# DLRM top tower: embedding gathers, pairwise dot products, three-layer MLP

A Trainium2 kernel in raw Bass, and a series of changes to it. Each change is traced through the code, then its result is given.

The kernel walks the batch in tiles of 128 samples; 27 embedding tables give `F` = 27, `NQ` = 7 quads and `CI` = 7. Pool gathers rows into a ring, PE transposes them into `tp_ps`, and ACT and DVE split them into a high and a low part in `e`; the embedding weights are split the same way from a staging ring. PE forms the pair products by `gram` in two halves of `gram_ps`, ACT and DVE sum them into `y` and move them into `x_full`, and `embeddings_h1` and `pairs_h1` accumulate the first layer, which `layer2` and `layer3` finish. Several names share bytes: `stage_y`, `y` and `h1`; `stage_a` and `x_full`; `gram_ps`, `h1T_ps`, `h2T_ps` and `y_ps`. Counting semaphores order the engines; the Trainium skill, page "PSUM — Partial Sum Buffer", states that ScalarE and VectorE queues are strict FIFO and that matmuls complete in program order.

## The kernel

This version passes the check below.

~~~python
import concourse.bass as bass
from concourse import mybir
from contextlib import ExitStack
def dlrm_tower(nc, dense_ctx, ids, tables, W_top1, b_top1, W_top2, b_top2, W_top3, y_out):
    f32, f32r, i32 = mybir.dt.float32, mybir.dt.float32r, mybir.dt.int32
    ALU = mybir.AluOpType
    ACT = mybir.ActivationFunctionType
    P = 128
    B, F = ids.shape
    D = tables[0].shape[1]
    CTX = dense_ctx.shape[1]
    H1, H2 = W_top2.shape
    NT = B // P
    QF = 4
    NQ = -(-F // QF)
    RING = 14
    SPG = 4
    ROWS = P // SPG
    NG = P // SPG
    GP = 8
    PG = NG // GP
    FM = F + F % 2
    GM = SPG * FM
    GSTEP = 256
    CI = -(-(F + 1) // 4)
    CTX_AT = 3 * ROWS
    PER_DMA = 2
    STAGE_A, STAGE_Y = 10, 6
    STAGE = STAGE_A + STAGE_Y
    PAIR0 = F * D
    CTX0 = PAIR0 + F * (F - 1) // 2
    HC = H1 // P
    MC = H2 // P
    assert B == NT * P and D == P and CTX < ROWS and H1 == 512 and H2 == 256 and F == 4 * CI - 1 and F <= ROWS
    assert STAGE_Y * H1 <= NG * GM
    def pair_row(f):
        return PAIR0 + f * (F - 1) - f * (f - 1) // 2
    def place(f):
        return divmod(f, CI)
    def quad_features(q):
        return range(QF * q, min(QF * q + QF, F))
    ctx = ExitStack()
    with ctx:
        sizes = [("w_hi", F * H1), ("w_lo", F * H1), ("e", 2 * P * ROWS), ("wp", 2 * CI * H1), ("x", 2 * CI * P),
                 ("y", NG * GM), ("stage_a", STAGE_A * H1), ("w2", HC * H2), ("rows", RING * D), ("ident", P),
                 ("ids_sb", NT * F), ("ctx_sb", NT * CTX), ("b2", 8), ("w3", 8)]
        home, end = {}, -(-nc.sbuf_base // 32) * 32
        for name, n in sizes:
            home[name] = end
            end += -(-4 * n // 32) * 32
        def sb(name, shape, dt, at=None):
            return nc.alloc_sbuf_tensor_at(name, shape, dt, offset=home[name] if at is None else at)
        def sem(name):
            return ctx.enter_context(nc.semaphore(name))
        w_hi = sb("w_hi", [P, F, H1], f32r)
        w_lo = sb("w_lo", [P, F, H1], f32r)
        e = sb("e", [P, 2, P, ROWS], f32r)
        wp = sb("wp", [P, 2, CI, H1], f32r)
        w_pairs = sb("w_pairs", [P, CI, H1], f32, at=home["wp"] + 4 * CI * H1)
        x = sb("x", [P, 2, CI, P], f32r)
        x_hi, x_lo = x[:, 0, :, :], x[:, 1, :, :]
        y = sb("y", [P, NG * GM], f32)
        y_groups = y[:, :].rearrange("p (g m) -> p g m", m=GM)
        h1 = y[:, 0:H1]
        stage_y = y[:, 0:STAGE_Y * H1].rearrange("p (s n) -> p s n", n=H1)
        stage_a = sb("stage_a", [P, STAGE_A * H1], f32)
        x_full = stage_a[:, 0:CI * P].rearrange("p (c b) -> p c b", c=CI)
        h1T = stage_a[:, 2 * H1:3 * H1].rearrange("p (c b) -> p c b", c=HC)
        h2T = stage_a[:, 3 * H1:3 * H1 + MC * P].rearrange("p (m b) -> p m b", m=MC)
        y_row = stage_a[0:1, 4 * H1:4 * H1 + P]
        stage_s = stage_a[:, :].rearrange("p (s n) -> p s n", n=H1)
        w2 = sb("w2", [P, HC, H2], f32)
        rows = sb("rows", [P, RING, D], f32)
        ident = sb("ident", [P, P], f32)
        ids_sb = sb("ids_sb", [P, NT, F], i32)
        ctx_sb = sb("ctx_sb", [P, NT, CTX], f32)
        b2 = sb("b2", [P, MC], f32)
        w3 = sb("w3", [P, MC], f32)
        h1_ps = [ctx.enter_context(nc.psum_tensor(f"h1_ps{i}", [P, H1], f32)) for i in range(2)]
        tp_ps = [ctx.enter_context(nc.psum_tensor(f"tp_ps{i}", [P, QF, P], f32)) for i in range(2)]
        gram_ps = ctx.enter_context(nc.psum_tensor("gram_ps", [P, 4 * 512], f32))
        h1T_ps = [gram_ps[:, 512 * i:512 * i + HC // 2 * P] for i in range(2)]
        h2T_ps = [gram_ps[:, 512 * m:512 * m + P] for m in range(MC)]
        y_ps = gram_ps[0:1, 512 * MC:512 * MC + P]
        ids0_loaded = sem("ids0_loaded")
        ids_loaded = sem("ids_loaded")
        ctx_loaded = sem("ctx_loaded")
        ident_zeroed = sem("ident_zeroed")
        ident_ready = sem("ident_ready")
        pads_ready = sem("pads_ready")
        rows_landed = [sem(f"rows_landed{i}") for i in range(RING)]
        w_landed = [sem(f"w_landed{i}") for i in range(STAGE // PER_DMA)]
        pairs_zeroed = sem("pairs_zeroed")
        pairs_loaded = sem("pairs_loaded")
        w_hi_ready = sem("w_hi_ready")
        w_lo_ready = sem("w_lo_ready")
        small_loaded = sem("small_loaded")
        transposed = sem("transposed")
        e_hi_ready = sem("e_hi_ready")
        e_lo_ready = sem("e_lo_ready")
        gram_done = sem("gram_done")
        e_used = sem("e_used")
        half_a_ready = sem("half_a_ready")
        y_sum_ready = sem("y_sum_ready")
        x_zeroed = sem("x_zeroed")
        x_act_moved = sem("x_act_moved")
        x_dve_moved = sem("x_dve_moved")
        x_hi_ready = sem("x_hi_ready")
        x_lo_ready = sem("x_lo_ready")
        wp_hi_ready = sem("wp_hi_ready")
        wp_lo_ready = sem("wp_lo_ready")
        h1_done = sem("h1_done")
        h1_ready = sem("h1_ready")
        h1_transposed = sem("h1_transposed")
        h1T_dve_ready = sem("h1T_dve_ready")
        h1T_act_ready = sem("h1T_act_ready")
        h2_done = sem("h2_done")
        h2_act_ready = sem("h2_act_ready")
        h2_dve_ready = sem("h2_dve_ready")
        y_done = sem("y_done")
        y_ready = sem("y_ready")
        y_stored = sem("y_stored")
        def features(part, f0, f1):
            return e[:, part, :, f0:f1].rearrange("p b f -> p f b")
        def stage(c, n=1):
            s = c % STAGE
            return stage_s[:, s:s + n, :] if s < STAGE_A else stage_y[:, s - STAGE_A:s - STAGE_A + n, :]
        def w_sem(c):
            return w_landed[c % STAGE // PER_DMA]
        def w_count(c):
            return 16 * (c // STAGE + 1)
        def gram_view(part, b):
            banks = gram_ps[:, part % 2 * PG * GSTEP:(part % 2 + 1) * PG * GSTEP]
            return banks.rearrange("p (g m) -> p g m", m=GSTEP)[:, :, b * GM:(b + 1) * GM]
        def moves(half, s):
            gs = slice(half * NG // 2, (half + 1) * NG // 2)
            for q in range(4):
                n = min(CI, F - CI * q)
                to = x_full[ROWS * q:ROWS * q + F, 0:n, :].rearrange("p c (g s) -> p c g s", s=SPG)
                at = s * FM + CI * q
                yield to[:, :, gs, s], y_groups[ROWS * s:ROWS * s + F, gs, at:at + n].rearrange("p g c -> p c g")
        def pair_weight_loads():
            for f in range(F - 1):
                q, c = place(f)
                yield w_pairs[ROWS * q + f + 1:ROWS * q + F, c, :], W_top1[pair_row(f):pair_row(f) + F - 1 - f, :]
            for q in range(4):
                f = 0
                while f < min(CI * (q + 1), F) - 1:
                    g0, g1 = max(CI * q, f + 1), min(CI * (q + 1), F)
                    c = place(g0)[1]
                    at = pair_row(f) + g0 - f - 1
                    if f + 1 < g0 and f + 2 < CI * q + 1:
                        step = pair_row(f + 1) - pair_row(f) - 1
                        src = W_top1[at:at + 2 * step, :].rearrange("(a c) n -> a c n", a=2)[:, 0:g1 - g0, :]
                        yield w_pairs[ROWS * q + f:ROWS * q + f + 2, c:c + g1 - g0, :], src
                        f += 2
                    else:
                        src = W_top1[at:at + g1 - g0, :].rearrange("(a c) n -> a c n", a=1)
                        yield w_pairs[ROWS * q + f:ROWS * q + f + 1, c:c + g1 - g0, :], src
                        f += 1
            yield w_pairs[CTX_AT:CTX_AT + CTX, CI - 1, :], W_top1[CTX0:CTX0 + CTX, :]
            yield w_pairs[CTX_AT + CTX:CTX_AT + CTX + 1, CI - 1, :], b_top1.rearrange("(a n) -> a n", a=1)
        X_RUNS = [(P, 0, 3), (P, 3, CI - 1), (CTX_AT, CI - 1, CI)]
        NR = len(X_RUNS)
        def run_of(part, run):
            partitions, c0, c1 = run
            return part[0:partitions, c0:c1, :]
        N_PAIR_LOADS = len(list(pair_weight_loads()))
        block = ctx.enter_context(nc.Block())
        @block.sync
        def _(sp):
            ids_v = ids.rearrange("(t p) f -> p t f", p=P)
            sp.dma_start(ids_sb[:, 0, :], ids_v[:, 0, :]).then_inc(ids0_loaded, 16)
            for c in range(0, F, PER_DMA):
                n = min(PER_DMA, F - c)
                if c >= STAGE:
                    sp.wait_ge(w_lo_ready, c + n - STAGE)
                if c >= 6:
                    sp.wait_ge(rows_landed[(c - 6) % RING], 16 * ((c - 6) // RING + 1))
                sp.dma_start(stage(c, n),
                             W_top1[c * D:(c + n) * D, :].rearrange("(c p) n -> p c n", p=P)).then_inc(w_sem(c), 16)
                if c == 0:
                    sp.dma_start(ids_sb[:, 1:NT, :], ids_v[:, 1:NT, :]).then_inc(ids_loaded, 16)
                    sp.dma_start(ctx_sb[:, :, :], dense_ctx.rearrange("(t p) f -> p t f", p=P)).then_inc(ctx_loaded, 16)
            sp.wait_ge(pairs_zeroed, 1)
            for dst, src in pair_weight_loads():
                sp.dma_start(dst, src).then_inc(pairs_loaded, 16)
            sp.dma_start(w2[:, :, :], W_top2.rearrange("(c p) n -> p c n", p=P)).then_inc(small_loaded, 16)
            sp.dma_start(b2[:, :], b_top2.rearrange("(m p) -> p m", p=P),
                         allow_slow_non_contiguous=True).then_inc(small_loaded, 16)
            sp.dma_start(w3[:, :], W_top3.rearrange("(m p) o -> p (m o)", p=P),
                         allow_slow_non_contiguous=True).then_inc(small_loaded, 16)
            for t in range(NT):
                sp.wait_ge(y_ready, t + 1)
                sp.dma_start(y_out[t * P:(t + 1) * P, :].rearrange("p o -> o p"), y_row).then_inc(y_stored, 16)
            sp.wait_ge(y_stored, 16 * NT)
        @block.gpsimd
        def _(pool):
            nc.gpsimd.memset(ident[:, :], 0.0).then_inc(ident_zeroed, 1)
            pool.wait_ge(ident_zeroed, 1)
            nc.gpsimd.affine_select(out=ident[:, :], in_=ident[:, :], compare_op=ALU.not_equal, fill=1.0,
                                    base=0, pattern=[[-1, P]], channel_multiplier=1).then_inc(ident_ready, 1)
            for k in range(NT * NQ):
                t, q = divmod(k, NQ)
                if k == 0:
                    pool.wait_ge(ids0_loaded, 16)
                if k == NQ:
                    pool.wait_ge(ids_loaded, 16)
                for f in quad_features(q):
                    n = t * F + f
                    if n >= RING:
                        old_t, old_f = divmod(n - RING, F)
                        pool.wait_ge(transposed, old_t * NQ + old_f // QF + 1)
                    nc.gpsimd.indirect_dma_start(
                        rows[:, n % RING, :], None, tables[f],
                        bass.IndirectOffsetOnAxis(ids_sb[:, t, f:f + 1], 0)).then_inc(rows_landed[n % RING], 16)
        @block.scalar
        def _(act):
            def split_w(c):
                act.wait_ge(w_sem(c), w_count(c))
                nc.scalar.activation(w_hi[:, c, :], stage(c)[:, 0, :], ACT.Copy).then_inc(w_hi_ready, 1)
            def split_e(t, q):
                k = t * NQ + q
                fs = quad_features(q)
                if q == 0 and t >= 1:
                    act.wait_ge(e_used, NQ * t)
                    act.wait_ge(gram_done, GP * t)
                act.wait_ge(transposed, k + 1)
                last = nc.scalar.activation(features(0, fs[0], fs[-1] + 1), tp_ps[k % 2][:, 0:len(fs), :], ACT.Copy)
                if q == NQ - 1:
                    if t == 0:
                        act.wait_ge(pads_ready, 3)
                    else:
                        act.wait_ge(h1_done, t)
                    last = nc.scalar.activation(x_hi[CTX_AT:CTX_AT + CTX, CI - 1, :],
                                                tp_ps[k % 2][0:CTX, QF - 1, :], ACT.Copy)
                last.then_inc(e_hi_ready, 1)
            def half_a(t, part):
                act.wait_ge(gram_done, GP * t + part + 1)
                if part == 0 and t == 0:
                    act.wait_ge(w_lo_ready, F)
                if part == 0 and t >= 1:
                    act.wait_ge(h1_transposed, 2 * t)
                nc.scalar.activation(y_groups[:, part * PG:(part + 1) * PG, :], gram_view(part, 0), ACT.Copy,
                                     scale=0.5).then_inc(half_a_ready, 1)
            def move_x(t, half, s):
                act.wait_ge(y_sum_ready, GP * t + GP // 2 * (half + 1))
                if t == 0:
                    act.wait_ge(x_zeroed, 1)
                if t >= 1:
                    act.wait_ge(x_lo_ready, NR * t)
                for dst, src in moves(half, s):
                    last = nc.scalar.activation(dst, src, ACT.Copy)
                if half == 1 and s == 1:
                    last.then_inc(x_act_moved, 1)
            def split_x(t):
                act.wait_ge(x_act_moved, t + 1)
                act.wait_ge(x_dve_moved, t + 1)
                if t >= 1:
                    act.wait_ge(h1_done, t)
                for run in X_RUNS:
                    nc.scalar.activation(run_of(x_hi, run), run_of(x_full, run), ACT.Copy).then_inc(x_hi_ready, 1)
            def split_wp():
                act.wait_ge(pairs_loaded, 16 * N_PAIR_LOADS)
                for c in range(CI):
                    nc.scalar.activation(wp[:, 0, c, :], w_pairs[:, c, :], ACT.Copy).then_inc(wp_hi_ready, 1)
            def relu_h1(t):
                act.wait_ge(h1_done, t + 1)
                for half in range(2):
                    cols = slice(half * H1 // 2, (half + 1) * H1 // 2)
                    nc.scalar.activation(h1[:, cols], h1_ps[t % 2][:, cols], ACT.Relu).then_inc(h1_ready, 1)
            def copy_h1T(t):
                act.wait_ge(h1_transposed, 2 * t + 2)
                nc.scalar.activation(h1T[:, HC // 2:HC, :].rearrange("p c b -> p (c b)"), h1T_ps[1],
                                     ACT.Copy).then_inc(h1T_act_ready, 1)
            def relu_h2(t):
                act.wait_ge(h2_done, MC * t + 1)
                nc.scalar.activation(h2T[:, 0, :], h2T_ps[0], ACT.Relu, bias=b2[:, 0:1]).then_inc(h2_act_ready, 1)
            def sums(t, first, end):
                for part in range(first, end):
                    half_a(t, part)
            for q in range(NQ):
                for c in quad_features(q):
                    split_w(c)
                split_e(0, q)
            for t in range(1, NT):
                u = t - 1
                sums(u, 0, GP)
                split_e(t, 0)
                if u >= 1:
                    relu_h2(u - 1)
                split_e(t, 1)
                move_x(u, 0, 0)
                move_x(u, 0, 1)
                split_e(t, 2)
                move_x(u, 1, 0)
                move_x(u, 1, 1)
                split_x(u)
                split_e(t, 3)
                if t == 1:
                    split_wp()
                split_e(t, 4)
                relu_h1(u)
                split_e(t, 5)
                copy_h1T(u)
                if t == NT - 1:
                    relu_h2(u)
                split_e(t, 6)
            u = NT - 1
            sums(u, 0, 5)
            move_x(u, 0, 0)
            sums(u, 5, 6)
            move_x(u, 0, 1)
            sums(u, 6, 8)
            move_x(u, 1, 0)
            move_x(u, 1, 1)
            split_x(u)
            relu_h1(u)
            copy_h1T(u)
            relu_h2(u)
        @block.vector
        def _(dve):
            def split_w(c):
                dve.wait_ge(w_hi_ready, c + 1)
                nc.vector.tensor_tensor(w_lo[:, c, :], stage(c)[:, 0, :], w_hi[:, c, :],
                                        ALU.subtract).then_inc(w_lo_ready, 1)
            def split_e(t, q):
                k = t * NQ + q
                fs = quad_features(q)
                dve.wait_ge(e_hi_ready, k + 1)
                last = nc.vector.tensor_tensor(features(1, fs[0], fs[-1] + 1), tp_ps[k % 2][:, 0:len(fs), :],
                                               features(0, fs[0], fs[-1] + 1), ALU.subtract)
                if q == NQ - 1:
                    last = nc.vector.tensor_tensor(x_lo[CTX_AT:CTX_AT + CTX, CI - 1, :],
                                                   tp_ps[k % 2][0:CTX, QF - 1, :],
                                                   x_hi[CTX_AT:CTX_AT + CTX, CI - 1, :], ALU.subtract)
                last.then_inc(e_lo_ready, 1)
            def add_b(t, part):
                dve.wait_ge(half_a_ready, GP * t + part + 1)
                sums = y_groups[:, part * PG:(part + 1) * PG, :]
                nc.vector.tensor_tensor(sums, sums, gram_view(part, 1), ALU.add).then_inc(y_sum_ready, 1)
            def move_x(t, half, s):
                dve.wait_ge(y_sum_ready, GP * t + GP // 2 * (half + 1))
                dve.wait_ge(x_zeroed, 1)
                if t >= 1:
                    dve.wait_ge(x_lo_ready, NR * t)
                for dst, src in moves(half, s):
                    last = nc.vector.tensor_copy(dst, src)
                if half == 1 and s == 3:
                    last.then_inc(x_dve_moved, 1)
            def split_x(t):
                for i, run in enumerate(X_RUNS):
                    dve.wait_ge(x_hi_ready, NR * t + i + 1)
                    nc.vector.tensor_tensor(run_of(x_lo, run), run_of(x_full, run), run_of(x_hi, run),
                                            ALU.subtract).then_inc(x_lo_ready, 1)
            def split_wp():
                for c in range(CI):
                    dve.wait_ge(wp_hi_ready, c + 1)
                    nc.vector.tensor_tensor(wp[:, 1, c, :], w_pairs[:, c, :], wp[:, 0, c, :],
                                            ALU.subtract).then_inc(wp_lo_ready, 1)
            def copy_h1T(t):
                dve.wait_ge(h1_transposed, 2 * t + 1)
                nc.vector.tensor_copy(h1T[:, 0:HC // 2, :].rearrange("p c b -> p (c b)"),
                                      h1T_ps[0]).then_inc(h1T_dve_ready, 1)
            def relu_h2(t):
                dve.wait_ge(h2_done, MC * t + 2)
                nc.vector.tensor_scalar(h2T[:, 1, :], h2T_ps[1], b2[:, 1:2], 0.0, ALU.add,
                                        ALU.max).then_inc(h2_dve_ready, 1)
            def copy_y(t):
                dve.wait_ge(y_done, t + 1)
                if t >= 1:
                    dve.wait_ge(y_stored, 16 * t)
                nc.vector.tensor_copy(y_row, y_ps).then_inc(y_ready, 1)
            def sums(t, first, end):
                for part in range(first, end):
                    add_b(t, part)
            nc.vector.memset(w_pairs[:, :, :], 0.0).then_inc(pairs_zeroed, 1)
            nc.vector.memset(x_hi[CTX_AT:P, CI - 1, :].bitcast(f32), 1.0).then_inc(pads_ready, 1)
            nc.vector.memset(x_lo[CTX_AT:P, CI - 1, :].bitcast(f32), 0.0).then_inc(pads_ready, 1)
            nc.vector.memset(e[:, :, :, F:ROWS].bitcast(f32), 0.0).then_inc(pads_ready, 1)
            for q in range(NQ):
                for c in quad_features(q):
                    split_w(c)
                split_e(0, q)
            dve.wait_ge(w_lo_ready, F)
            nc.vector.memset(x_full, 0.0).then_inc(x_zeroed, 1)
            for t in range(1, NT):
                u = t - 1
                sums(u, 0, GP)
                split_e(t, 0)
                if u >= 1:
                    relu_h2(u - 1)
                split_e(t, 1)
                if u >= 1:
                    copy_y(u - 1)
                move_x(u, 0, 2)
                move_x(u, 0, 3)
                split_e(t, 2)
                move_x(u, 1, 2)
                move_x(u, 1, 3)
                split_x(u)
                split_e(t, 3)
                if t == 1:
                    split_wp()
                split_e(t, 4)
                split_e(t, 5)
                copy_h1T(u)
                if t == NT - 1:
                    relu_h2(u)
                    copy_y(u)
                split_e(t, 6)
            u = NT - 1
            sums(u, 0, 5)
            move_x(u, 0, 2)
            sums(u, 5, 6)
            move_x(u, 0, 3)
            sums(u, 6, 8)
            move_x(u, 1, 2)
            move_x(u, 1, 3)
            split_x(u)
            copy_h1T(u)
            relu_h2(u)
            copy_y(u)
        @block.tensor
        def _(pe):
            def transposes(t, q):
                k = t * NQ + q
                if k == 0:
                    pe.wait_ge(ident_ready, 1)
                if k >= 2:
                    pe.wait_ge(e_lo_ready, k - 1)
                for i, f in enumerate(quad_features(q)):
                    n = t * F + f
                    pe.wait_ge(rows_landed[n % RING], 16 * (n // RING + 1))
                    last = nc.tensor.transpose(tp_ps[k % 2][:, i, :], rows[:, n % RING, :], ident[:, :])
                if q == NQ - 1:
                    if t == 0:
                        pe.wait_ge(ctx_loaded, 16)
                    last = nc.tensor.transpose(tp_ps[k % 2][0:CTX, QF - 1, :], ctx_sb[:, t, :], ident[:, :])
                last.then_inc(transposed, 1)
            def embeddings_h1(t, q, first=0, end=QF):
                if q == 0 and first == 0 and t >= 2:
                    pe.wait_ge(h1_ready, 2 * (t - 1))
                pe.wait_ge(e_lo_ready, t * NQ + q + 1)
                for f in quad_features(q)[first:end]:
                    if t == 0:
                        pe.wait_ge(w_lo_ready, f + 1)
                    out, hi, lo = h1_ps[t % 2][:, :], features(0, f, f + 1)[:, 0, :], features(1, f, f + 1)[:, 0, :]
                    nc.tensor.matmul(out, hi, w_hi[:, f, :], start=f == 0, stop=False)
                    nc.tensor.matmul(out, hi, w_lo[:, f, :], start=False, stop=False)
                    last = nc.tensor.matmul(out, lo, w_hi[:, f, :], start=False, stop=False)
                    if f == quad_features(q)[-1]:
                        last.then_inc(e_used, 1)
            def gram(t, part):
                if part == 0:
                    pe.wait_ge(e_lo_ready, (t + 1) * NQ)
                    if t == 0:
                        pe.wait_ge(pads_ready, 3)
                    if t >= 1:
                        pe.wait_ge(h1T_dve_ready, t)
                        pe.wait_ge(h1T_act_ready, t)
                    if t == NT - 1:
                        pe.wait_ge(y_ready, t)
                    elif t >= 2:
                        pe.wait_ge(y_ready, t - 1)
                if part >= 2:
                    pe.wait_ge(y_sum_ready, GP * t + part - 1)
                for g in range(PG):
                    b = SPG * (part * PG + g)
                    at = (part % 2 * PG + g) * GSTEP
                    pair = e[:, :, b:b + SPG, :]
                    last = nc.tensor.matmul(gram_ps[:, at:at + 2 * GM],
                                            pair[:, 0, :, :].rearrange("p s f -> p (s f)"),
                                            pair[:, :, :, 0:FM], start=True, stop=True)
                last.then_inc(gram_done, 1)
            def pairs_h1(t, first=0, end=CI):
                for c in range(first, end):
                    for i, (_, start, _) in enumerate(X_RUNS):
                        if c == start:
                            pe.wait_ge(x_lo_ready, NR * t + i + 1)
                    if t == 0:
                        pe.wait_ge(wp_lo_ready, c + 1)
                    out = h1_ps[t % 2][:, :]
                    nc.tensor.matmul(out, x_hi[:, c, :], wp[:, 0, c, :], start=False, stop=False)
                    nc.tensor.matmul(out, x_hi[:, c, :], wp[:, 1, c, :], start=False, stop=False)
                    last = nc.tensor.matmul(out, x_lo[:, c, :], wp[:, 0, c, :], start=False, stop=c == CI - 1)
                if end == CI:
                    last.then_inc(h1_done, 1)
            def transpose_h1(t):
                for half in range(2):
                    pe.wait_ge(h1_ready, 2 * t + half + 1)
                    for i in range(HC // 2):
                        c = half * HC // 2 + i
                        last = nc.tensor.transpose(h1T_ps[half][:, i * P:(i + 1) * P], h1[:, c * P:(c + 1) * P],
                                                   ident[:, :])
                    last.then_inc(h1_transposed, 1)
            def layer2(t):
                if t == 0:
                    pe.wait_ge(small_loaded, 48)
                for m in range(MC):
                    for c in range(HC):
                        if m == 0 and c == 0:
                            pe.wait_ge(h1T_dve_ready, t + 1)
                        if m == 0 and c == HC // 2:
                            pe.wait_ge(h1T_act_ready, t + 1)
                        if t + 2 < NT and c == 0:
                            pe.wait_ge(y_sum_ready, GP * (t + 2) - 1)
                        last = nc.tensor.matmul(h2T_ps[m], w2[:, c, m * P:(m + 1) * P], h1T[:, c, :],
                                                start=c == 0, stop=c == HC - 1)
                    last.then_inc(h2_done, 1)
            def layer3(t):
                if t + 2 < NT:
                    pe.wait_ge(y_sum_ready, GP * (t + 2))
                pe.wait_ge(h2_act_ready, t + 1)
                nc.tensor.matmul(y_ps, w3[:, 0:1], h2T[:, 0, :], start=True, stop=False)
                pe.wait_ge(h2_dve_ready, t + 1)
                nc.tensor.matmul(y_ps, w3[:, 1:2], h2T[:, 1, :], start=False, stop=True).then_inc(y_done, 1)
            def grams(t):
                gram(t, 0)
                gram(t, 1)
                embeddings_h1(t, 6, 0, 1)
                gram(t, 2)
                embeddings_h1(t, 6, 1, 2)
                gram(t, 3)
                embeddings_h1(t, 6, 2)
                gram(t, 4)
                if t + 1 < NT:
                    transposes(t + 1, 0)
                gram(t, 5)
                gram(t, 6)
                gram(t, 7)
            transposes(0, 0)
            for q in range(1, NQ):
                transposes(0, q)
                embeddings_h1(0, q - 1)
            for t in range(1, NT):
                u = t - 1
                grams(u)
                if u >= 1:
                    layer2(u - 1)
                transposes(t, 1)
                embeddings_h1(t, 0)
                if u >= 1:
                    layer3(u - 1)
                transposes(t, 2)
                embeddings_h1(t, 1)
                transposes(t, 3)
                embeddings_h1(t, 2)
                if t >= 2:
                    pairs_h1(u, 0, 3)
                transposes(t, 4)
                embeddings_h1(t, 3)
                if t == 1:
                    pairs_h1(u, 0, 3)
                else:
                    pairs_h1(u, 3)
                transposes(t, 5)
                if t == 1:
                    pairs_h1(u, 3)
                embeddings_h1(t, 4)
                transpose_h1(u)
                if t == NT - 1:
                    layer2(u)
                transposes(t, 6)
                embeddings_h1(t, 5)
                if t == NT - 1:
                    layer3(u)
            u = NT - 1
            grams(u)
            pairs_h1(u)
            transpose_h1(u)
            layer2(u)
            layer3(u)
_TABLES = [f"tbl_{f}" for f in range(27)]
_INS = ["dense_ctx", "ids"] + _TABLES + ["W_top1", "b_top1", "W_top2", "b_top2", "W_top3"]
def kernel(**inputs):
    import numpy as _np
    import concourse.bacc as _bacc
    from concourse import mybir as _mybir
    from concourse.bass_utils import run_bass_kernel_spmd as _run
    nc = _bacc.Bacc("TRN2", target_bir_lowering=False, num_devices=1, dynamic_dma_scratch_size=2048)
    arrays, aps = {}, {}
    for name in _INS:
        a = _np.ascontiguousarray(inputs[name])
        arrays[f"in_{name}"] = a
        aps[name] = nc.dram_tensor(f"in_{name}", a.shape, _mybir.dt.from_np(a.dtype), kind="ExternalInput").ap()
    y = nc.dram_tensor("out_y", (aps["ids"].shape[0], 1), _mybir.dt.from_np(_np.dtype("float32")),
                       kind="ExternalOutput").ap()
    dlrm_tower(nc, aps["dense_ctx"], aps["ids"], [aps[n] for n in _TABLES], aps["W_top1"], aps["b_top1"],
               aps["W_top2"], aps["b_top2"], aps["W_top3"], y)
    return _run(nc, [arrays], core_ids=[0]).results[0]["out_y"]
~~~

## The check

Each version is built for the chip and then run in the instruction-level simulator with its race detector on. The run must end, and the outputs must be finite and agree with the reference within bounds. A version can fail by a data race (a PSUM bank conflict among them), a semaphore race, a deadlock, NaN or inf, wrong values, a read of memory that it has not written, or a refusal by the build. The simulator fills memory that was never written with NaN and refuses most reads of bytes that still belong to an earlier tile.

## Change 1, to the kernel above

~~~diff
--- before.py
+++ after.py
@@ -222,8 +222,9 @@
             def split_e(t, q):
                 k = t * NQ + q
                 fs = quad_features(q)
-                if q == 0 and t >= 1:
-                    act.wait_ge(e_used, NQ * t)
+                if t >= 1:
+                    act.wait_ge(e_used, NQ * (t - 1) + q + 1)
+                if t >= 1 and q == 0:
                     act.wait_ge(gram_done, GP * t)
                 act.wait_ge(transposed, k + 1)
                 last = nc.scalar.activation(features(0, fs[0], fs[-1] + 1), tp_ps[k % 2][:, 0:len(fs), :], ACT.Copy)
@@ -285,27 +286,32 @@
                 split_e(0, q)
             for t in range(1, NT):
                 u = t - 1
-                sums(u, 0, GP)
+                sums(u, 0, 5)
+                move_x(u, 0, 0)
+                sums(u, 5, 6)
+                move_x(u, 0, 1)
+                sums(u, 6, GP)
                 split_e(t, 0)
                 if u >= 1:
                     relu_h2(u - 1)
                 split_e(t, 1)
-                move_x(u, 0, 0)
-                move_x(u, 0, 1)
+                move_x(u, 1, 0)
                 split_e(t, 2)
-                move_x(u, 1, 0)
                 move_x(u, 1, 1)
                 split_x(u)
                 split_e(t, 3)
                 if t == 1:
                     split_wp()
                 split_e(t, 4)
+                split_e(t, 5)
                 relu_h1(u)
-                split_e(t, 5)
-                copy_h1T(u)
-                if t == NT - 1:
+                if t < NT - 1:
+                    split_e(t, 6)
+                    copy_h1T(u)
+                else:
+                    copy_h1T(u)
                     relu_h2(u)
-                split_e(t, 6)
+                    split_e(t, 6)
             u = NT - 1
             sums(u, 0, 5)
             move_x(u, 0, 0)
@@ -386,17 +392,19 @@
             nc.vector.memset(x_full, 0.0).then_inc(x_zeroed, 1)
             for t in range(1, NT):
                 u = t - 1
-                sums(u, 0, GP)
+                sums(u, 0, 5)
+                move_x(u, 0, 2)
+                sums(u, 5, 6)
+                move_x(u, 0, 3)
+                sums(u, 6, GP)
                 split_e(t, 0)
                 if u >= 1:
                     relu_h2(u - 1)
                 split_e(t, 1)
                 if u >= 1:
                     copy_y(u - 1)
-                move_x(u, 0, 2)
-                move_x(u, 0, 3)
+                move_x(u, 1, 2)
                 split_e(t, 2)
-                move_x(u, 1, 2)
                 move_x(u, 1, 3)
                 split_x(u)
                 split_e(t, 3)
@@ -404,11 +412,14 @@
                     split_wp()
                 split_e(t, 4)
                 split_e(t, 5)
-                copy_h1T(u)
-                if t == NT - 1:
+                if t < NT - 1:
+                    split_e(t, 6)
+                    copy_h1T(u)
+                else:
+                    copy_h1T(u)
                     relu_h2(u)
+                    split_e(t, 6)
                     copy_y(u)
-                split_e(t, 6)
             u = NT - 1
             sums(u, 0, 5)
             move_x(u, 0, 2)
@@ -518,52 +529,61 @@
             def grams(t):
                 gram(t, 0)
                 gram(t, 1)
-                embeddings_h1(t, 6, 0, 1)
+                embeddings_h1(t, 5, 0, 1)
                 gram(t, 2)
-                embeddings_h1(t, 6, 1, 2)
+                embeddings_h1(t, 5, 1, 2)
                 gram(t, 3)
-                embeddings_h1(t, 6, 2)
+                embeddings_h1(t, 5, 2, 3)
                 gram(t, 4)
+                embeddings_h1(t, 5, 3, 4)
                 if t + 1 < NT:
                     transposes(t + 1, 0)
                 gram(t, 5)
+                embeddings_h1(t, 6, 0, 1)
                 gram(t, 6)
+                embeddings_h1(t, 6, 1, 2)
                 gram(t, 7)
+                embeddings_h1(t, 6, 2)
             transposes(0, 0)
-            for q in range(1, NQ):
+            transposes(0, 1)
+            for q in range(2, NQ):
                 transposes(0, q)
-                embeddings_h1(0, q - 1)
+                embeddings_h1(0, q - 2)
             for t in range(1, NT):
                 u = t - 1
                 grams(u)
+                transposes(t, 1)
                 if u >= 1:
                     layer2(u - 1)
-                transposes(t, 1)
+                transposes(t, 2)
                 embeddings_h1(t, 0)
                 if u >= 1:
                     layer3(u - 1)
-                transposes(t, 2)
+                transposes(t, 3)
                 embeddings_h1(t, 1)
-                transposes(t, 3)
+                transposes(t, 4)
                 embeddings_h1(t, 2)
                 if t >= 2:
                     pairs_h1(u, 0, 3)
-                transposes(t, 4)
+                transposes(t, 5)
+                if t >= 2:
+                    pairs_h1(u, 3)
                 embeddings_h1(t, 3)
                 if t == 1:
-                    pairs_h1(u, 0, 3)
+                    pairs_h1(u)
+                if t < NT - 1:
+                    transposes(t, 6)
+                    if t == 1:
+                        embeddings_h1(t, 4)
+                    transpose_h1(u)
+                    if t > 1:
+                        embeddings_h1(t, 4)
                 else:
-                    pairs_h1(u, 3)
-                transposes(t, 5)
-                if t == 1:
-                    pairs_h1(u, 3)
-                embeddings_h1(t, 4)
-                transpose_h1(u)
-                if t == NT - 1:
+                    transpose_h1(u)
+                    embeddings_h1(t, 4, 0, 2)
                     layer2(u)
-                transposes(t, 6)
-                embeddings_h1(t, 5)
-                if t == NT - 1:
+                    transposes(t, 6)
+                    embeddings_h1(t, 4, 2)
                     layer3(u)
             u = NT - 1
             grams(u)
~~~

The change makes `split_e` wait on `e_used` quad by quad, moves parts of `move_x` between the sums, and reorders embeddings, transposes and the small layers. Two things are to be checked: whether each `e_used` count covers the last `embeddings_h1` read of the quad being overwritten, and whether the new orders on the tensor, scalar and vector engines let every wait be reached.

`e_used` rises once per quad, on the matmul of `quad_features(q)[-1]`. PE issues quads 0 to 4 of a tile in order and then quads 5 and 6 inside `grams`; partial calls such as `embeddings_h1(t, 4, 0, 2)` stop before the quad's last feature and raise nothing. Seven raises per tile in quad order make `NQ * (t - 1) + q + 1` the end of reading quad `q` of tile `t - 1`. PE's other reader, `gram`, is covered by `gram_done` at `GP * t` before quad 0.

Inside the sums, `move_x(u, 0, 0)` and `move_x(u, 0, 2)` need `y_sum_ready` at 4 more than `GP * u`, given by `add_b(u, 3)` queued ahead. `transposes(t, q)` from quad 2 on needs, of ACT and DVE, only the split of quad `q - 2`. `layer2(u - 1)` precedes `transposes(t, 2)`, so both `relu_h2(u - 1)` calls are fed. `pairs_h1(u)` needs `split_x(u)` and, at `t` 1, `split_wp`, both queued before `split_e(t, 4)`; `relu_h1(u)` follows it. In the last trip `copy_h1T(u)` and `relu_h2(u)` precede `split_e(t, 6)`, as `layer2(u)` precedes `transposes(t, 6)`. Every wait is reached.

Verdict: it passes the check.

Result: the version passed the check.

## Change 2, on top of change 1

~~~diff
--- before.py
+++ after.py
@@ -94,6 +94,7 @@
         pairs_loaded = sem("pairs_loaded")
         w_hi_ready = sem("w_hi_ready")
         w_lo_ready = sem("w_lo_ready")
+        gather_issued = sem("gather_issued")
         small_loaded = sem("small_loaded")
         transposed = sem("transposed")
         e_hi_ready = sem("e_hi_ready")
@@ -213,7 +214,8 @@
                         pool.wait_ge(transposed, old_t * NQ + old_f // QF + 1)
                     nc.gpsimd.indirect_dma_start(
                         rows[:, n % RING, :], None, tables[f],
-                        bass.IndirectOffsetOnAxis(ids_sb[:, t, f:f + 1], 0)).then_inc(rows_landed[n % RING], 16)
+                        bass.IndirectOffsetOnAxis(ids_sb[:, t, f:f + 1], 0),
+                        engine_sem=gather_issued if t == 0 else None).then_inc(rows_landed[n % RING], 16)
         @block.scalar
         def _(act):
             def split_w(c):
@@ -328,6 +330,9 @@
         def _(dve):
             def split_w(c):
                 dve.wait_ge(w_hi_ready, c + 1)
+                dve.wait_ge(gather_issued, min(c + 3, F))
+                if c % QF > 0:
+                    nc.vector.memset(e[:, 0, 0:50, F:ROWS].bitcast(f32), 0.0)
                 nc.vector.tensor_tensor(w_lo[:, c, :], stage(c)[:, 0, :], w_hi[:, c, :],
                                         ALU.subtract).then_inc(w_lo_ready, 1)
             def split_e(t, q):
@@ -470,10 +475,12 @@
                     if t >= 1:
                         pe.wait_ge(h1T_dve_ready, t)
                         pe.wait_ge(h1T_act_ready, t)
-                    if t == NT - 1:
-                        pe.wait_ge(y_ready, t)
-                    elif t >= 2:
-                        pe.wait_ge(y_ready, t - 1)
+                small = t if t == NT - 1 else t - 1
+                if part == 0 and small >= 1:
+                    pe.wait_ge(h2_act_ready, small)
+                    pe.wait_ge(h2_dve_ready, small)
+                if part == 1 and small >= 1:
+                    pe.wait_ge(y_ready, small)
                 if part >= 2:
                     pe.wait_ge(y_sum_ready, GP * t + part - 1)
                 for g in range(PG):
~~~

The change paces DVE's `split_w` with a new `gather_issued` semaphore, adds memsets of `e` padding there, and splits the waits of `gram` between parts 0 and 1. Two things are to be checked: whether the added memsets are ordered against the earlier memset of the same bytes and the reads by `gram`, and whether every `gather_issued` count is reached without a cycle.

DVE's opening memset of `e[:, :, :, F:ROWS]` writes columns 27 to 31 of all 128 samples in both parts and raises `pads_ready`. The first chunk with `c % QF > 0` is 1, and its added memset writes columns 27 to 31 of samples 0 to 49 in part 0, a subset of the same bytes. In front of it DVE waits for `w_hi_ready` at 2, raised by ACT, and `gather_issued` at 4, raised by Pool's gathers. ACT got there on the first weight load, for which SP waited on nothing, and those gathers waited only on `ident_zeroed` and `ids0_loaded`. None of these counts carries a completion of DVE, and DVE never waits on `pads_ready`. Two writes of one range are unordered by any semaphore: a data race. A chip would not be harmed, because both store 0.0. The reads by `gram` are ordered, through `e_lo_ready` at 7.

The largest `gather_issued` count is 27 at chunk 24. Gather 26 needs `transposed` at 4, and `transposes(0, 3)` needs `e_lo_ready` at 2, long reached by then. That place has no cycle; the race at chunk 1 decides.

Verdict: it fails with a data race.

Result: the version failed with a data race.

~~~text
RaceCondition: Single-core race (core 0)
WRITE(e_51) without proper synchronization with prior op WRITE(e_51) which is DVE instruction #4, but this WRITE is only synchronized with DVE instructions through #0.
Prior Instruction I-986 : DVE Memset out=[dt.float32@e_51_set+27:[[8192, 128], [32, 256], [1, 5]]] mode=Const constant=0  update:S[pads_ready]++1
Current Instruction I-992 : DVE Memset wait:S[gather_issued]>=4 out=[dt.float32@e_51_set+27:[[8192, 128], [32, 50], [1, 5]]] mode=Const constant=0 
~~~

## Change 3, to the kernel above

~~~diff
--- before.py
+++ after.py
@@ -456,13 +456,16 @@
                     pe.wait_ge(e_lo_ready, (t + 1) * NQ)
                     if t == 0:
                         pe.wait_ge(pads_ready, 3)
+                        pe.wait_ge(w_lo_ready, F)
                     if t >= 1:
                         pe.wait_ge(h1T_dve_ready, t)
                         pe.wait_ge(h1T_act_ready, t)
-                    if t == NT - 1:
-                        pe.wait_ge(y_ready, t)
-                    elif t >= 2:
-                        pe.wait_ge(y_ready, t - 1)
+                small = t if t == NT - 1 else t - 1
+                if part == 0 and small >= 1:
+                    pe.wait_ge(h2_act_ready, small)
+                    pe.wait_ge(h2_dve_ready, small)
+                if part == 1 and small >= 1:
+                    pe.wait_ge(y_ready, small)
                 if part >= 2:
                     pe.wait_ge(y_sum_ready, GP * t + part - 1)
                 for g in range(PG):
~~~

The change makes `gram` wait for `h2_act_ready` and `h2_dve_ready` before part 0 and `y_ready` before part 1, and adds a `w_lo_ready` wait for the first tile. Two things are to be checked: whether part 0 writes only banks of `gram_ps` whose readers those two semaphores cover, and whether `y_ps` is read before part 1 overwrites its bank.

`gram` puts part 0 at columns 0 to 1023 of `gram_ps`, two banks of 512 fp32 values, and part 1 at columns 1024 to 2047. In the first two banks also lie `h1T_ps`, whose readers are covered by the kept waits on `h1T_dve_ready` and `h1T_act_ready` at `t`, and `h2T_ps`, read only by the two `relu_h2` functions. Before `gram(t, 0)` PE has issued `layer2` for tiles 0 to `t - 2`, and in the last trip also `t - 1`. That is `small` tiles, so both counts at `small` cover every such read. `layer3(small - 1)` waited on the same two counts earlier on PE's queue, so they are met.

`y_ps` starts at column `512 * MC`, which is 1024. Part 0 does not touch its bank; part 1 is the first that does, and it waits for `y_ready` at `small`, raised by `copy_y(small - 1)` after its read. `layer3(small - 1)` and that copy are queued ahead of `grams(t)` and `sums(t, ...)`, so the count comes. `w_lo_ready` at 27 is also reached, since DVE queues `split_w(26)` before `split_e(0, 6)`, whose `e_lo_ready` count the same `gram` needs.

Verdict: it passes the check.

Result: the version passed the check.

## Change 4, to the kernel above

~~~diff
--- before.py
+++ after.py
@@ -192,7 +192,7 @@
                          allow_slow_non_contiguous=True).then_inc(small_loaded, 16)
             for t in range(NT):
                 sp.wait_ge(y_ready, t + 1)
-                sp.dma_start(y_out[t * P:(t + 1) * P, :].rearrange("p o -> o p"), y_row).then_inc(y_stored, 16)
+                sp.dma_start(y_out[t * P:(t + 1) * P, :].rearrange("p o -> o p"), y_row[0:1, :]).then_inc(y_stored, 16)
             sp.wait_ge(y_stored, 16 * NT)
         @block.gpsimd
         def _(pool):
@@ -246,9 +246,9 @@
             def move_x(t, half, s):
                 act.wait_ge(y_sum_ready, GP * t + GP // 2 * (half + 1))
                 if t == 0:
-                    act.wait_ge(x_zeroed, 1)
+                    act.wait_ge(pads_ready, 3)
                 if t >= 1:
-                    act.wait_ge(x_lo_ready, NR * t)
+                    act.wait_ge(h1_done, t)
                 for dst, src in moves(half, s):
                     last = nc.scalar.activation(dst, src, ACT.Copy)
                 if half == 1 and s == 1:
~~~

The change slices `y_row` explicitly in the output store, and makes ACT's `move_x` wait on `pads_ready` for the first tile and on `h1_done` for later ones. Two things are to be checked: whether `h1_done` implies that the previous tile's `split_x` has finished reading `x_full`, and whether ACT's first moves into `x_full` are ordered after the memset that clears it.

`h1_done` rises on the last matmul of `pairs_h1(t - 1)`, at chunk 6. Before chunks 0, 3 and 6 PE waits for `x_lo_ready` at `NR * (t - 1) + i + 1`, so the last wait is `3 * t`. Those three raises are DVE's subtractions in `split_x(t - 1)`, which read `x_full`, and each of them waited for the matching `x_hi_ready`, raised by ACT's copy out of `x_full`. `h1_done` at `t` therefore means that both readers are finished. ACT already waited for this count in `split_e(t, 6)`, queued ahead of `move_x(t, ...)`, so it cannot block.

`pads_ready` at 3 counts the three opening memsets of `x_hi`, `x_lo` and `e`, none of which clears `x_full`. The other wait decides: `y_sum_ready` at 4 for half 0 is raised by `add_b(0, 0)` to `add_b(0, 3)`. DVE queues them behind `nc.vector.memset(x_full, 0.0)`, its queue is strict FIFO, and three ops stand between the memset and the fourth raise. ACT's first move comes after the clearing.

`y_row` has one partition, so `y_row[0:1, :]` names the same bytes.

Verdict: it passes the check.

Result: the version passed the check.

## Change 5, on top of change 1

~~~diff
--- before.py
+++ after.py
@@ -1,3 +1,4 @@
+import itertools
 import concourse.bass as bass
 from concourse import mybir
 from contextlib import ExitStack
@@ -94,6 +95,8 @@
         pairs_loaded = sem("pairs_loaded")
         w_hi_ready = sem("w_hi_ready")
         w_lo_ready = sem("w_lo_ready")
+        gather_issued = sem("gather_issued")
+        spaced = sem("spaced")
         small_loaded = sem("small_loaded")
         transposed = sem("transposed")
         e_hi_ready = sem("e_hi_ready")
@@ -213,7 +216,8 @@
                         pool.wait_ge(transposed, old_t * NQ + old_f // QF + 1)
                     nc.gpsimd.indirect_dma_start(
                         rows[:, n % RING, :], None, tables[f],
-                        bass.IndirectOffsetOnAxis(ids_sb[:, t, f:f + 1], 0)).then_inc(rows_landed[n % RING], 16)
+                        bass.IndirectOffsetOnAxis(ids_sb[:, t, f:f + 1], 0),
+                        engine_sem=gather_issued if t == 0 else None).then_inc(rows_landed[n % RING], 16)
         @block.scalar
         def _(act):
             def split_w(c):
@@ -470,10 +474,12 @@
                     if t >= 1:
                         pe.wait_ge(h1T_dve_ready, t)
                         pe.wait_ge(h1T_act_ready, t)
-                    if t == NT - 1:
-                        pe.wait_ge(y_ready, t)
-                    elif t >= 2:
-                        pe.wait_ge(y_ready, t - 1)
+                small = t if t == NT - 1 else t - 1
+                if part == 0 and small >= 1:
+                    pe.wait_ge(h2_act_ready, small)
+                    pe.wait_ge(h2_dve_ready, small)
+                if part == 1 and small >= 1:
+                    pe.wait_ge(y_ready, small)
                 if part >= 2:
                     pe.wait_ge(y_sum_ready, GP * t + part - 1)
                 for g in range(PG):
~~~

The change has the first tile's gathers signal `gather_issued`, declares `spaced`, and splits the small-layer waits of `gram` between part 0 and part 1. Two things are to be checked: whether `h2_act_ready` and `h2_dve_ready` cover every reader of the banks that part 0 overwrites, and whether the `y_ready` wait before part 1 protects `y_ps` and can always be reached.

Part 0 of `gram` writes columns 0 to 1023 of `gram_ps`, its first two banks. Besides the previous gram parts, two things are read there: `h1T_ps` by `copy_h1T`, counted by the waits at `t` that stay, and `h2T_ps[0]` and `h2T_ps[1]`, at columns 0 and 512, by ACT's and DVE's `relu_h2`. In trip `t` PE issues `layer2(t - 2)`, and in the last trip `layer2(t - 1)` too. So `t - 1` tiles, or `t` in the last, have been read when `h2_act_ready` and `h2_dve_ready` stand at `small`. `layer3(small - 1)` asked for the same counts earlier on PE.

`y_ps` lies at column 1024, in the third bank, which of the `gram` parts only the odd ones write. `y_ready` at `small` rises when `copy_y(small - 1)` has read it, and part 1 waits there. DVE queues `copy_y(u - 1)` behind `split_e(t, 1)`, and in the last trip `copy_y(u)` behind `split_e(t, 6)`; PE issues `layer3` for both, and `transposes(t, 6)`, ahead of the following `grams`. The count is reached.

No line waits on `gather_issued`, and `spaced` is neither raised nor awaited.

Verdict: it passes the check.

Result: the version passed the check.

## Change 6, on top of change 5

~~~diff
--- before.py
+++ after.py
@@ -1,4 +1,3 @@
-import itertools
 import concourse.bass as bass
 from concourse import mybir
 from contextlib import ExitStack
@@ -95,8 +94,6 @@
         pairs_loaded = sem("pairs_loaded")
         w_hi_ready = sem("w_hi_ready")
         w_lo_ready = sem("w_lo_ready")
-        gather_issued = sem("gather_issued")
-        spaced = sem("spaced")
         small_loaded = sem("small_loaded")
         transposed = sem("transposed")
         e_hi_ready = sem("e_hi_ready")
@@ -216,8 +213,7 @@
                         pool.wait_ge(transposed, old_t * NQ + old_f // QF + 1)
                     nc.gpsimd.indirect_dma_start(
                         rows[:, n % RING, :], None, tables[f],
-                        bass.IndirectOffsetOnAxis(ids_sb[:, t, f:f + 1], 0),
-                        engine_sem=gather_issued if t == 0 else None).then_inc(rows_landed[n % RING], 16)
+                        bass.IndirectOffsetOnAxis(ids_sb[:, t, f:f + 1], 0)).then_inc(rows_landed[n % RING], 16)
         @block.scalar
         def _(act):
             def split_w(c):
@@ -226,9 +222,8 @@
             def split_e(t, q):
                 k = t * NQ + q
                 fs = quad_features(q)
-                if t >= 1:
-                    act.wait_ge(e_used, NQ * (t - 1) + q + 1)
-                if t >= 1 and q == 0:
+                if q == 0 and t >= 1:
+                    act.wait_ge(e_used, NQ * t)
                     act.wait_ge(gram_done, GP * t)
                 act.wait_ge(transposed, k + 1)
                 last = nc.scalar.activation(features(0, fs[0], fs[-1] + 1), tp_ps[k % 2][:, 0:len(fs), :], ACT.Copy)
~~~

The change removes `gather_issued`, `spaced` and the `itertools` import, and makes `split_e` wait once per tile for `e_used` at `NQ * t`. Two things are to be checked: whether the tensor engine can issue all of the previous tile's `embeddings_h1` without needing the new tile's `split_e`, and whether that one wait protects every quad of `e` written afterwards.

In the version it starts from, PE issues quads 0 to 4 of tile `u` in its own trip, or ahead of the loop for tile 0, and quads 5 and 6 inside `grams(u)`, the last piece `embeddings_h1(u, 6, 2)` behind `gram(u, 7)`. What stands before it needs `y_sum_ready` up to 6 more than `GP * u`, given by the `half_a` and `add_b` calls of tile `u`, and `transposes(t, 0)`, which needs `e_lo_ready` at `7 * t - 1`, the split of quad 5 of tile `u`. The embeddings themselves need `e_lo_ready` up to `7 * t`. ACT and DVE queue all the sums of `u` ahead of `split_e(t, 0)`, so nothing here depends on the new tile's split, and `e_used` reaches `7 * t`.

That count is all seven quads of tile `t - 1`, and `gram_done` at `GP * t` is all eight parts, PE's other reader of `e`. Both waits stand on ACT's queue before quad 0; quads 1 to 6 are written behind them. DVE writes part 1 of a quad only after `e_hi_ready` at `k + 1`, raised on or behind ACT's write of that quad.

`gather_issued` and `spaced` had no waiter, so removing them holds nothing up.

Verdict: it passes the check.

Result: the version passed the check.

## Change 7, on top of change 5

~~~diff
--- before.py
+++ after.py
@@ -1,4 +1,3 @@
-import itertools
 import concourse.bass as bass
 from concourse import mybir
 from contextlib import ExitStack
@@ -80,6 +79,7 @@
         h1_ps = [ctx.enter_context(nc.psum_tensor(f"h1_ps{i}", [P, H1], f32)) for i in range(2)]
         tp_ps = [ctx.enter_context(nc.psum_tensor(f"tp_ps{i}", [P, QF, P], f32)) for i in range(2)]
         gram_ps = ctx.enter_context(nc.psum_tensor("gram_ps", [P, 4 * 512], f32))
+        w_ps = [gram_ps[:, 512 * i:512 * i + H1] for i in range(4)]
         h1T_ps = [gram_ps[:, 512 * i:512 * i + HC // 2 * P] for i in range(2)]
         h2T_ps = [gram_ps[:, 512 * m:512 * m + P] for m in range(MC)]
         y_ps = gram_ps[0:1, 512 * MC:512 * MC + P]
@@ -96,7 +96,6 @@
         w_hi_ready = sem("w_hi_ready")
         w_lo_ready = sem("w_lo_ready")
         gather_issued = sem("gather_issued")
-        spaced = sem("spaced")
         small_loaded = sem("small_loaded")
         transposed = sem("transposed")
         e_hi_ready = sem("e_hi_ready")
@@ -222,7 +221,12 @@
         def _(act):
             def split_w(c):
                 act.wait_ge(w_sem(c), w_count(c))
-                nc.scalar.activation(w_hi[:, c, :], stage(c)[:, 0, :], ACT.Copy).then_inc(w_hi_ready, 1)
+                last = nc.scalar.activation(w_hi[:, c, :], stage(c)[:, 0, :], ACT.Copy)
+                if c % 2 == 0:
+                    if c >= 8:
+                        act.wait_ge(w_lo_ready, c - 7)
+                    last = nc.scalar.activation(w_ps[c // 2 % 4], stage(c)[:, 0, :], ACT.Copy)
+                last.then_inc(w_hi_ready, 1)
             def split_e(t, q):
                 k = t * NQ + q
                 fs = quad_features(q)
@@ -332,8 +336,11 @@
         def _(dve):
             def split_w(c):
                 dve.wait_ge(w_hi_ready, c + 1)
-                nc.vector.tensor_tensor(w_lo[:, c, :], stage(c)[:, 0, :], w_hi[:, c, :],
-                                        ALU.subtract).then_inc(w_lo_ready, 1)
+                whole = w_ps[c // 2 % 4] if c % 2 == 0 else stage(c)[:, 0, :]
+                if c % 2 == 1:
+                    dve.wait_ge(gather_issued, min(c + 3, F))
+                    nc.vector.memset(e[:, 0, 0:50, F:ROWS].bitcast(f32), 0.0)
+                nc.vector.tensor_tensor(w_lo[:, c, :], whole, w_hi[:, c, :], ALU.subtract).then_inc(w_lo_ready, 1)
             def split_e(t, q):
                 k = t * NQ + q
                 fs = quad_features(q)
@@ -471,6 +478,7 @@
                     pe.wait_ge(e_lo_ready, (t + 1) * NQ)
                     if t == 0:
                         pe.wait_ge(pads_ready, 3)
+                        pe.wait_ge(w_lo_ready, F)
                     if t >= 1:
                         pe.wait_ge(h1T_dve_ready, t)
                         pe.wait_ge(h1T_act_ready, t)
~~~

The change copies even weight chunks into `w_ps` for DVE's subtraction, adds memsets of `e` padding before odd chunks, and makes the first `gram` wait on `w_lo_ready`. Two things are to be checked: whether each `w_ps` bank is read before ACT or `gram` overwrites it, and whether the added memsets are ordered against other accesses to the same bytes of `e`.

ACT copies an even chunk `c` into `w_ps[c // 2 % 4]`, so chunks `c` and `c - 8` share a bank. From chunk 8 on it first waits for `w_lo_ready` at `c - 7`, the count reached when DVE has subtracted chunk `c - 8`. `w_hi_ready` now rises on the copy into `w_ps`, so DVE reads a finished bank. The first `gram` waits for `w_lo_ready` at 27, after every subtraction. The banks hold.

The opening memset of `e[:, :, :, F:ROWS]` on DVE zeroes columns 27 to 31 for all 128 samples in both parts and raises `pads_ready`. Chunk 1 is the first odd one, and its memset zeroes the same columns of samples 0 to 49 in part 0. The waits in front of it are `w_hi_ready` at 2, from ACT, and `gather_issued` at 4, from Pool. Chunk 1 came with SP's first load, which waited on nothing, and the first four gathers waited only on `ident_zeroed` and `ids0_loaded`; neither chain passes through a completed DVE op. DVE waits on no semaphore that the opening memset raises. The two writes overlap unordered, which is a data race. On a chip both store 0.0, so no value would change.

Verdict: it fails with a data race.

Result: the version failed with a data race.

~~~text
RaceCondition: Single-core race (core 0)
WRITE(e_51) without proper synchronization with prior op WRITE(e_51) which is DVE instruction #4, but this WRITE is only synchronized with DVE instructions through #0.
Prior Instruction I-1010 : DVE Memset out=[dt.float32@e_51_set+27:[[8192, 128], [32, 256], [1, 5]]] mode=Const constant=0  update:S[pads_ready]++1
Current Instruction I-1015 : DVE Memset wait:S[gather_issued]>=4 out=[dt.float32@e_51_set+27:[[8192, 128], [32, 50], [1, 5]]] mode=Const constant=0 
~~~

## Change 8, on top of change 1

~~~diff
--- before.py
+++ after.py
@@ -1,3 +1,4 @@
+import itertools
 import concourse.bass as bass
 from concourse import mybir
 from contextlib import ExitStack
@@ -79,6 +80,7 @@
         h1_ps = [ctx.enter_context(nc.psum_tensor(f"h1_ps{i}", [P, H1], f32)) for i in range(2)]
         tp_ps = [ctx.enter_context(nc.psum_tensor(f"tp_ps{i}", [P, QF, P], f32)) for i in range(2)]
         gram_ps = ctx.enter_context(nc.psum_tensor("gram_ps", [P, 4 * 512], f32))
+        w_ps = [gram_ps[:, 512 * i:512 * i + H1] for i in range(4)]
         h1T_ps = [gram_ps[:, 512 * i:512 * i + HC // 2 * P] for i in range(2)]
         h2T_ps = [gram_ps[:, 512 * m:512 * m + P] for m in range(MC)]
         y_ps = gram_ps[0:1, 512 * MC:512 * MC + P]
@@ -94,6 +96,8 @@
         pairs_loaded = sem("pairs_loaded")
         w_hi_ready = sem("w_hi_ready")
         w_lo_ready = sem("w_lo_ready")
+        gather_issued = sem("gather_issued")
+        spaced = sem("spaced")
         small_loaded = sem("small_loaded")
         transposed = sem("transposed")
         e_hi_ready = sem("e_hi_ready")
@@ -213,12 +217,18 @@
                         pool.wait_ge(transposed, old_t * NQ + old_f // QF + 1)
                     nc.gpsimd.indirect_dma_start(
                         rows[:, n % RING, :], None, tables[f],
-                        bass.IndirectOffsetOnAxis(ids_sb[:, t, f:f + 1], 0)).then_inc(rows_landed[n % RING], 16)
+                        bass.IndirectOffsetOnAxis(ids_sb[:, t, f:f + 1], 0),
+                        engine_sem=gather_issued if t == 0 else None).then_inc(rows_landed[n % RING], 16)
         @block.scalar
         def _(act):
             def split_w(c):
                 act.wait_ge(w_sem(c), w_count(c))
-                nc.scalar.activation(w_hi[:, c, :], stage(c)[:, 0, :], ACT.Copy).then_inc(w_hi_ready, 1)
+                last = nc.scalar.activation(w_hi[:, c, :], stage(c)[:, 0, :], ACT.Copy)
+                if c % 2 == 0:
+                    if c >= 8:
+                        act.wait_ge(w_lo_ready, c - 7)
+                    last = nc.scalar.activation(w_ps[c // 2 % 4], stage(c)[:, 0, :], ACT.Copy)
+                last.then_inc(w_hi_ready, 1)
             def split_e(t, q):
                 k = t * NQ + q
                 fs = quad_features(q)
@@ -326,10 +336,20 @@
             relu_h2(u)
         @block.vector
         def _(dve):
+            n_spacers = itertools.count(1)
+            def spacer():
+                k = next(n_spacers)
+                dve.wait_ge(pads_ready, 3)
+                if k >= 2:
+                    dve.wait_ge(spaced, k - 1)
+                nc.vector.memset(e[:, 0, 0:50, F:ROWS].bitcast(f32), 0.0).then_inc(spaced, 1)
             def split_w(c):
                 dve.wait_ge(w_hi_ready, c + 1)
-                nc.vector.tensor_tensor(w_lo[:, c, :], stage(c)[:, 0, :], w_hi[:, c, :],
-                                        ALU.subtract).then_inc(w_lo_ready, 1)
+                whole = w_ps[c // 2 % 4] if c % 2 == 0 else stage(c)[:, 0, :]
+                if c % 2 == 1:
+                    dve.wait_ge(gather_issued, min(c + 3, F))
+                    spacer()
+                nc.vector.tensor_tensor(w_lo[:, c, :], whole, w_hi[:, c, :], ALU.subtract).then_inc(w_lo_ready, 1)
             def split_e(t, q):
                 k = t * NQ + q
                 fs = quad_features(q)
~~~

The change copies even weight chunks into `w_ps` for DVE's subtraction and, before odd chunks, waits on `gather_issued` and runs a `spacer` memset of `e` padding. Two things are to be checked: whether each `w_ps` bank is read before ACT or `gram` overwrites it, and whether `pads_ready`, `spaced` and the later waits order every `spacer` against other accesses to those bytes.

An even chunk `c` goes to `w_ps[c // 2 % 4]`; bank 0 serves chunks 0, 8, 16 and 24, bank 1 serves 2, 10, 18 and 26. From chunk 8 on ACT waits for `w_lo_ready` at `c - 7`, reached when DVE has subtracted chunk `c - 8`, the bank's earlier tenant. The first `gram` waits for `e_lo_ready` at 7, raised by the second op of DVE's `split_e(0, 6)`. That call is queued behind `split_w(26)`, the last reader, on a strict FIFO queue, so `gram` overwrites only banks that have been read.

The 13 odd chunks from 1 to 25 run one `spacer` each. `pads_ready` at 3 needs all three memsets that raise it, the one of `e[:, :, :, F:ROWS]` included, and spacer `k` waits for `spaced` at `k - 1`, the completion of the one before. `split_e` and `embeddings_h1` use columns 0 to 26 of `e`, while a spacer writes 27 to 31. Only `gram` reads those, behind `e_lo_ready` at 7, and `split_e(0, 6)` is queued after the last spacer. `gather_issued` reaches 27 for chunk 25: gather 26 needs `transposed` at 4, which needs `e_lo_ready` at 2.

Verdict: it passes the check.

Result: the version passed the check.

## Change 9, on top of change 5

~~~diff
--- before.py
+++ after.py
@@ -330,8 +330,18 @@
             relu_h2(u)
         @block.vector
         def _(dve):
+            n_spacers = itertools.count(1)
+            def spacer():
+                k = next(n_spacers)
+                dve.wait_ge(pads_ready, 3)
+                if k >= 2:
+                    dve.wait_ge(spaced, k - 1)
+                nc.vector.memset(e[:, 0, 0:50, F:ROWS].bitcast(f32), 0.0).then_inc(spaced, 1)
             def split_w(c):
                 dve.wait_ge(w_hi_ready, c + 1)
+                dve.wait_ge(gather_issued, min(c + 3, F))
+                if c % QF > 0:
+                    spacer()
                 nc.vector.tensor_tensor(w_lo[:, c, :], stage(c)[:, 0, :], w_hi[:, c, :],
                                         ALU.subtract).then_inc(w_lo_ready, 1)
             def split_e(t, q):
~~~

The change makes DVE's `split_w` wait on `gather_issued` and, for all but the first chunk of each quad, run a `spacer` memset of `e` padding chained through `spaced`. Two things are to be checked: whether each `gather_issued` count is reached although gathers wait on `transposed`, and whether every `spacer` is ordered against the initial memset and the reads by `gram`.

DVE's chunk `c` needs `min(c + 3, F)` gathers issued, so the newest is gather `c + 2`, or 26 for the last chunks. Gathers 0 to 13 wait on no transposes. Gather `n` from 14 on waits for `transposed` at `(n - 14) // 4 + 1`: 1 for gathers 14 to 17, 2 for 18 to 21, 3 for 22 to 25 and 4 for 26. Chunk 20 thus needs `transposes(0, 2)`, which waits for `e_lo_ready` at 1, and chunk 24 needs `transposes(0, 3)`, which waits for 2 and stands behind `embeddings_h1(0, 0)` with `w_lo_ready` at 4. By chunk 20 DVE has issued `split_e` for quads 0 to 4 and 20 subtractions. Each count comes from earlier work.

Six quads give three spacers each and the last quad two, 20 in all. Each waits for `pads_ready` at 3, hence for the opening memset of columns 27 to 31, and from the second on for `spaced` at `k - 1`, the spacer before it. `gram(0, 0)` reads those columns only after `e_lo_ready` at 7, raised by `split_e(0, 6)`, which DVE queues behind chunk 26 and its spacer. Writes and reads are ordered.

Verdict: it passes the check.

Result: the version passed the check.

## Change 10, to the kernel above

~~~diff
--- before.py
+++ after.py
@@ -13,7 +13,7 @@
     NT = B // P
     QF = 4
     NQ = -(-F // QF)
-    RING = 14
+    RING = 16
     SPG = 4
     ROWS = P // SPG
     NG = P // SPG
@@ -25,7 +25,7 @@
     CI = -(-(F + 1) // 4)
     CTX_AT = 3 * ROWS
     PER_DMA = 2
-    STAGE_A, STAGE_Y = 10, 6
+    STAGE_A, STAGE_Y = 8, 6
     STAGE = STAGE_A + STAGE_Y
     PAIR0 = F * D
     CTX0 = PAIR0 + F * (F - 1) // 2
~~~

The change enlarges the `rows` ring from 14 to 16 slots and shrinks `stage_a` from 10 to 8 chunks. Two things are to be checked: whether `stage`, `w_sem` and `w_count` still give each weight load a free slot and matching semaphore count, and whether the `transposed` and `rows_landed` waits still match the slot of `rows` being reused.

`STAGE` becomes 14, with slots 0 to 7 in `stage_a` and 8 to 13 in `stage_y`. Loads start at even chunks and 14 and 8 are even, so no pair straddles a border. `w_landed` has seven semaphores, one per pair of slots. A load from chunk 14 on waits for `w_lo_ready` at `c + n - 14`: 2 for chunk 14, 13 for chunk 26, which has `n` = 1 and takes slot 12 from chunk 12. The subtractions have then freed the slots. `w_count(26)` is 32 on `w_landed[6]`, whose first 16 came from the load of chunks 12 and 13. `y_row` ends at column 2176 of 4096, inside the smaller `stage_a`, and the buffers together need 768 words fewer.

Gather `n` takes slot `n % RING` and from 16 on waits for `transposed` of the quad that held `n - 16`, since `divmod(n - RING, F)` uses the same 16. PE waits for `rows_landed[n % RING]` at `16 * (n // RING + 1)`, the raise of that very gather. SP's chunk 26 looks at gather 20, which needs `transposed` at 2; the first two quads need no weights, so no circle forms.

Verdict: it passes the check.

Result: the version passed the check.

## Change 11, on top of change 5

~~~diff
--- before.py
+++ after.py
@@ -396,11 +396,7 @@
             nc.vector.memset(x_full, 0.0).then_inc(x_zeroed, 1)
             for t in range(1, NT):
                 u = t - 1
-                sums(u, 0, 5)
-                move_x(u, 0, 2)
-                sums(u, 5, 6)
-                move_x(u, 0, 3)
-                sums(u, 6, GP)
+                sums(u, 0, GP)
                 split_e(t, 0)
                 if u >= 1:
                     relu_h2(u - 1)
~~~

The change replaces the split sums, with `move_x(u, 0, 2)` and `move_x(u, 0, 3)` between them, by one `sums(u, 0, GP)` in DVE's tile loop. Two things are to be checked: whether `y_sum_ready` still advances as ACT and the tensor engine need, and whether every half and `s` of `moves` is copied into `x_full` for each tile before `split_x`.

`sums(u, 0, GP)` still runs `add_b` for parts 0 to 7, eight raises of `y_sum_ready` per tile. PE's `gram` needs at most 6 of a tile's raises before part 7, `layer2` and `layer3` need 7 and 8, and ACT's `move_x` needs 4 and 8. `x_dve_moved` rises only in `move_x(u, 1, 3)`, which stays. No wait starves.

`moves(half, s)` writes samples `4 * g + s`, with groups 0 to 15 for half 0. In the version it starts from, ACT moves `s` 0 and 1 and DVE moves `s` 2 and 3. After the change DVE's loop holds of the moves only `move_x(u, 1, 2)` and `move_x(u, 1, 3)`; half 0 with `s` 2 and 3 is moved by no engine, except for the last tile after the loop. The 32 samples 2, 3, 6, 7 up to 62 and 63 of every earlier tile keep the 0.0 of the memset that raises `x_zeroed`.

`split_x(u)` has no reason to wait longer and splits those zeros into `x_hi` and `x_lo`. `pairs_h1` then adds none of these samples' pair products to `h1_ps`, only dense and bias rows, so their outputs are finite but wrong.

Verdict: it gives wrong values.

Result: the version gave wrong values.

~~~text
output 0 (512, 1): relative error 2.181e-02 (under 2e-2 is asked for); farthest at (175, 0): 0.10162566602230072 for 0.09209893643856049
~~~

## Change 12, on top of change 8

~~~diff
--- before.py
+++ after.py
@@ -487,13 +487,16 @@
                     pe.wait_ge(e_lo_ready, (t + 1) * NQ)
                     if t == 0:
                         pe.wait_ge(pads_ready, 3)
+                        pe.wait_ge(w_lo_ready, F)
                     if t >= 1:
                         pe.wait_ge(h1T_dve_ready, t)
                         pe.wait_ge(h1T_act_ready, t)
-                    if t == NT - 1:
-                        pe.wait_ge(y_ready, t)
-                    elif t >= 2:
-                        pe.wait_ge(y_ready, t - 1)
+                small = t if t == NT - 1 else t - 1
+                if part == 0 and small >= 1:
+                    pe.wait_ge(h2_act_ready, small)
+                    pe.wait_ge(h2_dve_ready, small)
+                if part == 1 and small >= 1:
+                    pe.wait_ge(y_ready, small)
                 if part >= 2:
                     pe.wait_ge(y_sum_ready, GP * t + part - 1)
                 for g in range(PG):
~~~

The change adds a `w_lo_ready` wait before the first `gram` and splits the small-layer waits, with `h2_act_ready` and `h2_dve_ready` before part 0 and `y_ready` before part 1. Two things are to be checked: whether all reads of `w_ps` precede the first write by `gram`, and whether each part's waits cover the readers of the `gram_ps` banks it overwrites.

`w_ps` is the four 512-column banks of `gram_ps`, read only by DVE's subtractions of the 14 even chunks. Each of these raises `w_lo_ready`, as do the 13 odd ones, so 27 means that every read of `w_ps` is over; each even one also followed `w_hi_ready`, raised by ACT's copy into the bank. `gram(0, 0)` now waits for 27 ahead of its first matmul, and parts 1 to 7 follow on the same queue. DVE queues `split_w(26)` before `split_e(0, 6)`, so the count comes before the `e_lo_ready` at 7 that PE also needs.

Part 0 overwrites columns 0 to 1023. Besides the sums, their readers are `copy_h1T`, under the kept waits at `t`, and ACT's and DVE's `relu_h2`. PE has issued `layer2` for exactly `small` tiles by then, so `h2_act_ready` and `h2_dve_ready` at `small` cover them, and `layer3(small - 1)` waited on both already. Part 1 starts at column 1024, where `y_ps` lies, and waits for `y_ready` at `small`, raised by `copy_y(small - 1)`. Its `layer3` is issued before `grams(t)`, and DVE queues the copy before the sums of `t`, so the wait is reached.

Verdict: it passes the check.

Result: the version passed the check.

## Change 13, on top of change 3

~~~diff
--- before.py
+++ after.py
@@ -456,7 +456,6 @@
                     pe.wait_ge(e_lo_ready, (t + 1) * NQ)
                     if t == 0:
                         pe.wait_ge(pads_ready, 3)
-                        pe.wait_ge(w_lo_ready, F)
                     if t >= 1:
                         pe.wait_ge(h1T_dve_ready, t)
                         pe.wait_ge(h1T_act_ready, t)
~~~

The change removes the wait for `w_lo_ready` at `F` from the tensor engine's first `gram`. Two things are to be checked: whether each read of `w_lo` in `embeddings_h1` is still ordered after DVE's write by a wait of its own, and whether `half_a` writes `y` only after `split_w` has finished with the chunks of `stage_y` that share its bytes.

`w_lo` is written once, by DVE's `split_w(c)`, which raises `w_lo_ready` after each chunk. The only reader is `embeddings_h1`, whose second matmul takes `w_lo[:, f, :]`. For tile 0 it calls `pe.wait_ge(w_lo_ready, f + 1)` ahead of the matmuls of every feature, also in the pieces inside `grams(0)`, where features 24, 25 and 26 wait for 25, 26 and 27. Later tiles are issued behind these waits on PE's queue, when all 27 chunks exist. `gram` itself reads only `e`, under `e_lo_ready` at 7 and `pads_ready` at 3, and writes `gram_ps`, which holds no weights in this version.

`stage_y` is columns 0 to 3071 of `y` and serves slots 10 to 15, that is chunks 10 to 15 and chunk 26. `half_a(0, 0)` is the first write of sums into `y`, and ACT carries its own `act.wait_ge(w_lo_ready, F)` there. At 27 DVE has subtracted every chunk, and each subtraction came after ACT's copy of that chunk raised `w_hi_ready`, so neither engine still reads a stage. Parts 1 to 7 follow on ACT's queue, and `add_b` waits for `half_a_ready`.

Verdict: it passes the check.

Result: the version passed the check.
